# A change to a kernel

A Trainium2 kernel in raw Bass. Each change is traced through the code before it is run; then its result is given, and at the end why.

## The inputs

From the reference program:

~~~python
kernel_name = 'mk_metaformer_d4_conv_nhwc384_r4_c60a18'
~~~

The reference program's inputs, by name, type and shape:

~~~text
x: float32 [16, 16, 16, 96]
L0_conv_Wqkv: float32 [96, 288]
L0_conv_bqkv: float32 [288]
L0_conv_Wm: float32 [96, 96]
L0_conv_bm: float32 [96]
L0_conv_rel_table: float32 [49, 3]
L0_ffn_W1: float32 [384, 96]
L0_ffn_b1: float32 [384]
L0_ffn_W2: float32 [96, 384]
L0_ffn_b2: float32 [96]
L1_conv_w_qkv: float32 [96, 288]
L1_conv_w_out: float32 [96, 96]
L1_conv_b_out: float32 [96]
L1_ffn_gate_w: float32 [96, 4]
L1_ffn_gate_b: float32 [4]
L1_ffn_w1: float32 [4, 96, 384]
L1_ffn_b1: float32 [4, 384]
L1_ffn_w2: float32 [4, 384, 96]
L1_ffn_b2: float32 [4, 96]
L2_conv_w_pw1: float32 [96, 192]
L2_conv_star_scale: float32 [1]
L2_conv_star_bias: float32 [1]
L2_conv_w1: float32 [2, 8, 24, 24]
L2_conv_b1: float32 [2, 8, 24]
L2_conv_w2: float32 [2, 8, 24, 24]
L2_conv_b2: float32 [2, 8, 24]
L2_conv_w_pw2: float32 [192, 96]
L2_ffn_gate_w: float32 [96, 4]
L2_ffn_gate_b: float32 [4]
L2_ffn_w1: float32 [4, 96, 384]
L2_ffn_b1: float32 [4, 384]
L2_ffn_w2: float32 [4, 384, 96]
L2_ffn_b2: float32 [4, 96]
L3_conv_pwconv1_w: float32 [96, 192]
L3_conv_act1_scale: float32 [1]
L3_conv_act1_bias: float32 [1]
L3_conv_fc1_w: float32 [96, 24]
L3_conv_mlp_scale: float32 [1]
L3_conv_mlp_bias: float32 [1]
L3_conv_fc2_w: float32 [24, 768]
L3_conv_complex_weights: float32 [14, 8, 4, 2]
L3_conv_pwconv2_w: float32 [192, 96]
L3_ffn_gate_w: float32 [96, 4]
L3_ffn_gate_b: float32 [4]
L3_ffn_w1: float32 [4, 96, 384]
L3_ffn_b1: float32 [4, 384]
L3_ffn_w2: float32 [4, 384, 96]
L3_ffn_b2: float32 [4, 96]
~~~

## The kernel

This version passes the check below. Parts that the changes do not touch are left out, as marked.

~~~python
import numpy as np
import concourse.bass as bass
from concourse import mybir
from contextlib import ExitStack
F32 = mybir.dt.float32
F32R = mybir.dt.float32r
ALU = mybir.AluOpType
ACT = mybir.ActivationFunctionType
AX = mybir.AxisListType
P = 128
IMGS, HW, C = 16, 16, 96
TOK = IMGS * HW * HW
TILES = TOK // P
GT = 4
GROUPS = TILES // GT
GTOK = GT * P
HEADS, DH = 3, 32
# ... lines 18 to 36 left out
def program(nc, a, out):
    ctx = ExitStack()
    with ctx:
        def sb(name, shape, dt=F32):
            return ctx.enter_context(nc.sbuf_tensor(name, shape, dt))
        def sem(name):
            return ctx.enter_context(nc.semaphore(name))
        PS = ctx.enter_context(nc.psum_tensor("PS", [P, 8, 512], F32))
        def bank(i, n=512, rows=P):
            return PS[0:rows, i, 0:n]
        TB = bank(7, 512, C)
        GP = PS[:, 4, EXP * C:EXP * C + GT * EXP]
        X = sb("X", [P, TILES * C])
# ... lines 50 to 67 left out
        WV = [sb(f"WV{i}", [C + 1, C]) for i in range(2)]
# ... lines 69 to 73 left out
        V = sb("V", [P, GT, C])
# ... lines 75 to 138 left out
        BL, BK, BR = 8, 24, 32
# ... lines 140 to 163 left out
        XV = [xv0[:], hflat[0][:, 2304:2304 + GTOK]]
        XW = [xv0[0:C, :], PT[:].rearrange("p h t -> p (h t)")[0:C, GT * HEADS * 64:GT * HEADS * 64 + GTOK]]
        QB01, KB, VW = (5, 4), (4, 5), 6
# ... lines 167 to 195 left out
        tp_pe, hi_a, lo_v, xt_used = (sem(n) for n in ("tp_pe", "hi_a", "lo_v", "xt_used"))
        xu = [sem(f"x_updated{i}") for i in range(8)]
        q_pe, k_pe, q_a, k_a, v_a, s_pe, sc_r, sc_a, mx_v, sub_v, exp_a = (
            sem(n) for n in ("q_pe", "k_pe", "q_a", "k_a", "v_a", "s_pe", "sc_r", "sc_a", "mx_v", "sub_v", "exp_a"))
# ... lines 200 to 241 left out
        def has(g, n, least=0, most=GROUPS - 1):
            return not isinstance(g, int) or least <= g + n <= most
        HALF = (slice(0, P // 2), slice(P // 2, P))
        def after(eng, s, value):
            if not (isinstance(value, int) and value <= 0):
                eng.wait_ge(s, value)
        def chain(q):
            return sum(2 + 2 * (2 <= x < FG) for x in range(q))
        def scores(ka):
            if ka == 0:
                return PS[:, 5:6, 0:GT * HEADS * 32].rearrange("p b (u t h j) -> p (b u) t h j", u=2, t=2, h=HEADS)
            return PS[:, 2:5, 0:GT * 64].rearrange("p h (t j) -> p t h j", t=GT)
# ... lines 254 to 282 left out
        def _(sp):
            with nc.allow_non_contiguous_dma(reason="small weights"):
# ... lines 285 to 315 left out
                for _ in range(1):
# ... lines 317 to 345 left out
                    for k in range(2):
                        for r in range(2):
                            for h in range(2):
                                rows = slice(64 * h + BR * k, 64 * h + BR * k + BK)
                                for o in range(2):
                                    sp.dma_start(BW1[rows, :, r, 64 * o + BR * k:64 * o + BR * k + BK],
# ... lines 352 to 355 left out
                    for k in range(2):
                        for r in range(2):
                            for o in range(2):
                                rows, cols = (slice(64 * x + BR * k, 64 * x + BR * k + BK) for x in (r, o))
                                sp.dma_start(BW[1][rows, :, cols],
# ... lines 361 to 384 left out
            for g in range(GROUPS):
                sp.wait_ge(xu[7], g + 1)
# ... lines 387 to 390 left out
        def _(pool):
# ... lines 392 to 395 left out
            def normalise(m, eps, n, have, part, x, xn, turned, done):
                def rows(v):
# ... lines 398 to 410 left out
                pool.tensor_tensor(xn, x, rows(mean), ALU.subtract).then_inc(part, 1)
# ... lines 412 to 416 left out
                pool.tensor_tensor(xn, xn, rows(rs), ALU.mult).then_inc(done, 1)
# ... lines 418 to 425 left out
            def moe(phase, k, e):
                def body(g, p):
# ... lines 428 to 430 left out
                    if has(g, 0):
                        pool.wait_ge(gate_v, NGV * b + NGV)
                        after(pool, xu[phase], g)
# ... lines 434 to 445 left out
                    if has(g, 0):
# ... lines 447 to 449 left out
                        pool.tensor_tensor(x, x, GB[:, :, 0, :], ALU.add).then_inc(xu[phase], 1)
# ... lines 451 to 507 left out
        @block.scalar
        def _(act):
            with nc.allow_non_contiguous_dma(reason="small weights"):
                act.dma_start(ident[:], a["k_ident"]).then_inc(w_id, 16)
                act.dma_start(raw[0:C, 0:2 * C], a["L0_conv_Wqkv"][:, 0:2 * C]).then_inc(w_qkv, 16)
                act.dma_start(raw[C:C + 1, 0:2 * C], a["L0_conv_bqkv"].rearrange("(a n) -> a n", a=1)[:, 0:2 * C]).then_inc(w_qkv, 16)
                act.dma_start(BI[C:P], a["L0_conv_rel_table"]).then_inc(w_bias, 16)
                act.dma_start(bm0[C:P], a["k_bm0"]).then_inc(w_bias, 16)
                act.dma_start(bm1[C:P], a["k_bm1"]).then_inc(w_bias, 16)
                act.dma_start(raw[0:C, 2 * C:4 * C], a["L1_conv_w_qkv"][:, 0:2 * C]).then_inc(watt, 16)
                act.dma_start(WV[0][0:C, :], a["L0_conv_Wqkv"][:, 2 * C:3 * C]).then_inc(watt, 16)
                act.dma_start(WV[0][C:C + 1, :], a["L0_conv_bqkv"].rearrange("(a n) -> a n", a=1)[:, 2 * C:3 * C]).then_inc(watt, 16)
                act.dma_start(WV[1][0:C, :], a["L1_conv_w_qkv"][:, 2 * C:3 * C]).then_inc(watt, 16)
                act.dma_start(WM[0][0:C, :], a["L0_conv_Wm"]).then_inc(watt, 16)
                act.dma_start(WM[0][C:C + 1, :], a["L0_conv_bm"].rearrange("(a n) -> a n", a=1)).then_inc(watt, 16)
                act.dma_start(WM[1][0:C, :], a["L1_conv_w_out"]).then_inc(watt, 16)
                act.dma_start(WM[1][C:C + 1, :], a["L1_conv_b_out"].rearrange("(a n) -> a n", a=1)).then_inc(watt, 16)
            def prep_hi(m, p, ups=None):
                act.wait_ge(tp_pe, m + 1)
                if ups is None:
                    after(act, xt_used, m - 1)
                else:
                    act.wait_ge(up_pe, ups)
                act.activation(XH[p][0:C, :], turned(m), ACT.Copy).then_inc(hi_a, 1)
            def whole(m, p):
                after(act, xt_used, m - 1)
                act.activation(XV[p][0:C, :], turned(m), ACT.Copy).then_inc(xv_a, 1)
            def whole_gate(m, p):
                act.wait_ge(lo_v, m + 1)
                act.wait_ge(xt_used, m - 1)
                act.activation(XW[p], turned(m), ACT.Copy).then_inc(xv_a, 1)
            def ffn_hi(q):
                act.wait_ge(ft_pe, q + 1)
                act.activation(FH[0:C, :].rearrange("p (u n) -> p u n", u=2), PS[0:C, FT_BANKS[min(q, 1)], 0:3 * P], ACT.Copy)\
                   .then_inc(fh_a, 1)
            def ffn_out(q):
                act.wait_ge(fd_pe, 2 * q + 2)
                after(act, xu[1], q - 1)
                o = 3 if q < FG - 1 else 0
                act.activation(Y2[q % 2].rearrange("p (u t) c -> p u (t c)", u=2), PS[:, o:o + 2, 0:3 * C], ACT.Copy).then_inc(y2_a, 1)
            def attention(phase, ka):
                bs = 32 if ka == 0 else 64
                def body(g, p):
                    n, m = 8 * ka + g, 8 * ka + g
                    def copy_probs():
                        after(act, pv_pe, n)
                        for u in range(2):
                            act.wait_ge(ptp_pe, 2 * g + u + 1)
                            act.activation(PTC[:, u * 6 * bs:(u + 1) * 6 * bs], bank(u, 6 * bs), ACT.Copy).then_inc(pt_a, 1)
                    if ka == 1 and g == 0:
                        copy_probs()
                        prep_hi(m + 2, p)
                    if has(g, 2, 1) and not (ka == 1 and g == -1):
                        act.wait_ge(lo_v, m + 3)
                        whole(m + 2, p)
                    if has(g, 0) and ka == 1 and g > 0:
                        copy_probs()
                    if ka == 1 and g == GROUPS - 2:
                        whole_gate(m + 2, p)
                    if has(g, 1):
                        act.wait_ge(sub_v, n + 2)
                        act.activation(SC[:, 0:GT * HEADS * bs], SC[:, 0:GT * HEADS * bs], ACT.Exp).then_inc(exp_a, 1)
                    if ka == 1 and g == -1:
                        ffn_out(FG - 1)
                    def copy_keys():
                        after(act, s_pe, n + 2)
                        if ka == 1:
                            act.wait_ge(q_pe, n + 3)
                            act.activation(qT[0:C, :], bank(QB01[1], 512, C), ACT.Copy, scale=QSCALE).then_inc(q_a, 1)
                        act.wait_ge(k_pe, n + 3)
                        if ka == 1:
                            act.activation(KT[0:C, :], bank(KB[1], 512, C), ACT.Copy).then_inc(k_a, 1)
                        else:
                            for h in range(HEADS):
                                rows = slice(h * DH, (h + 1) * DH)
                                ins = act.activation(kT[rows, h, :], PS[rows, KB[0], :], ACT.Copy)
                            ins.then_inc(k_a, 1)
                            act.wait_ge(q_pe, n + 3)
                            act.activation(qT[0:C, :], bank(QB01[0], 512, C), ACT.Copy, scale=QSCALE).then_inc(q_a, 1)
                    if ka == 0 and has(g, 2):
# ... lines 588 to 593 stand in the diff
                                           PS[0:C, 0:2, 0:GTOK // 2].rearrange("c w (r q) -> c w r q", q=8), ACT.Copy).then_inc(ot_a, 1)
                        else:
                            act.activation(OT[0:C, :].rearrange("c (t q j) -> c q t j", t=GT, q=4),
                                           PS[0:C, 0:4, 0:GTOK // 4].rearrange("c q (t j) -> c q t j", t=GT), ACT.Copy).then_inc(ot_a, 1)
                    if ka == 1 and has(g, 2) and g > -2:
# ... lines 599 to 605 stand in the diff
                        ffn_hi(0)
                    if has(g, 3, 2, PREPS[phase]) and not (ka == 1 and g == -1):
                        prep_hi(m + 3, 1 - p)
                attention_walk(act, body, ka)
            act.wait_ge(bias_v, 2)
            act.wait_ge(ms_v, 1)
            for h in range(HEADS):
                ins = act.activation(kT[C:P, h, :].rearrange("p (r j) -> p r j", j=32),
                                     BI[C:P, h, :].unsqueeze(1).to_broadcast([P - C, GTOK // 32, 32]), ACT.Copy)
            ins.then_inc(bias_a, 1)
            prep_hi(0, 0)
            act.wait_ge(lo_v, 1)
            whole(0, 0)
            attention(0, 0)
            def ffn_y1(q, lo, hi):
                for j in range(lo, hi):
                    c, u = j // 2, j % 2
                    act.wait_ge(fu_pe, 6 * q + j + 1)
                    after(act, ge_a, 3 * (q - 1))
                    act.activation(Y1[q % 2][:, c, u * 3 * P:(u + 1) * 3 * P], bank(j % 3, 3 * P), ACT.Identity,
                                   bias=b1c[:, c:c + 1]).then_inc(y1_a, 1)
            def ffn_gelu(q, c):
                act.wait_ge(cl_v, 3 * q + c + 1)
                after(act, fd_pe, 2 * (q - 1))
                act.activation(YH[q % 2][:, c, :], Y1[q % 2][:, c, :], ACT.Gelu, scale=qs[:, 0:1]).then_inc(ge_a, 1)
            ffn_y1(0, 0, 6)
            ffn_hi(1)
            for q in range(FG - 1):
                ffn_y1(q + 1, 0, 3)
                ffn_gelu(q, 0)
                ffn_y1(q + 1, 3, 4)
                ffn_gelu(q, 1)
                ffn_y1(q + 1, 4, 5)
                if q > 0:
                    ffn_out(q - 1)
                ffn_y1(q + 1, 5, 6)
                ffn_gelu(q, 2)
                if q + 2 < FG:
                    ffn_hi(q + 2)
            prep_hi(8, 0)
            whole(8, 0)
            ffn_out(FG - 2)
            ffn_gelu(FG - 1, 0)
            ffn_gelu(FG - 1, 1)
            act.wait_ge(q_pe, 9)
            act.activation(qT[0:C, :], bank(2, 512, C), ACT.Copy, scale=QSCALE).then_inc(q_a, 1)
            act.wait_ge(k_pe, 9)
            act.activation(KT[0:C, :], bank(1, 512, C), ACT.Copy).then_inc(k_a, 1)
            ffn_gelu(FG - 1, 2)
            prep_hi(9, 1)
            whole(9, 1)
            attention(2, 1)
            def gelus(e, b, p, lo, hi):
                for c in GELUS[lo:hi]:
                    act.wait_ge(up_pe, CK * b + c + 1)
                    after(act, dn_pe, 4 * b - 4)
                    act.activation(H[p][:, c, :], bank(UB[c]), ACT.Gelu, bias=B1[e][:, c:c + 1]).then_inc(gelu_a, 1)
            def moe(phase, k, e):
                def body(g, p):
                    if opening(g) and e == 0:
                        whole_gate(8 * k + 1, 1)
                    if has(g, 1):
                        gelus(e, 8 * e + g + 1, 1 - p, 2 if opening(g) and e == 1 else 0, 3)
                    if has(g, 2, 2, PREPS[phase]):
                        prep_hi(8 * k + g + 2, p, CK * (8 * e + g + 1))
                    if has(g, 1):
                        gelus(e, 8 * e + g + 1, 1 - p, 3, 4)
                    if has(g, 2, 2):
                        whole_gate(8 * k + g + 2, p)
                    if has(g, 1):
                        gelus(e, 8 * e + g + 1, 1 - p, 4, CK)
                    if closing(g, phase) and phase == 3:
                        mix_relu(0, 3, -1)
                        mix_square(-1)
                        mix_spectrum(-1, 1)
                    if closing(g, phase) and phase == 5:
                        complex_weights()
                        routing_relu(0, 4)
                        mix_relu(1, 5, -1)
                        mix_star(-1, 0)
                        mix_star(-1, 1)
                        routing_exp(0, 4)
# ... lines 688 to 691 left out
            def mix_relu(kc, k, g):
# ... lines 693 to 696 left out
                for i in range(2):
                    if i == 1:
                        act.wait_ge(xt_used, 8 * k + g + 2)
# ... lines 700 to 715 left out
            def mix_spectrum(g, p):
                for n, j in enumerate(BY_IMAGE):
# ... lines 718 to 720 left out
                    act.activation(XP[1 - p][:, c, i, :, :], bank(dft_bank(g, j), 2 * FR).rearrange("p (r n) -> p r n", r=2), ACT.Copy,
# ... lines 722 to 725 left out
            def mix_image(g, p, i):
                act.wait_ge(dft_pe, 4 * (8 + g + 1) + 2 * i + 2)
                after(act, prod_v, 8 * g)
                act.activation(XF[1 - p][:, :, :, i, :], bank(dft3_bank(g, i), 512, C).rearrange("p (c r f) -> p c r f", c=2, r=2), ACT.Copy)\
                   .then_inc(xf_a, 2)
            def mix_out(kc, g):
# ... lines 732 to 734 left out
                act.activation(PF3, PS[:, PBK, 0:4 * C].rearrange("p (i n) -> p i n", i=2), ACT.Copy).then_inc(ps_a, 2)
# ... lines 736 to 772 left out
            def routing_hi(i, p):
                act.wait_ge(rt_pe, i + 1)
                after(act, w_pe, 4 * (i - 1))
                for row in (0, 64):
                    ins = act.activation(RT[p][row:row + NF, :, :].rearrange("p q c -> p (q c)"),
                                         bank(route_bank(i), 4 * C, NF), ACT.Copy)
                ins.then_inc(rt_h, 1)
            def complex_weights():
                for j in range(4):
                    act.wait_ge(cw_pe, j + 1)
                    act.activation(CW[:, 2 * j * HF:2 * (j + 1) * HF], bank(CWB[j], 2 * HF, NF), ACT.Copy,
# ... lines 784 to 813 left out
        def _(dve):
            dve.memset(kT[0:C], 0.0)
            for i in range(2):
                dve.memset(XH[i][C:C + 1, :].bitcast(F32), 1.0)
                dve.memset(XV[i][C:C + 1, :], 1.0)
# ... lines 819 to 827 left out
            def prep_stats(m, n, prev, this):
# ... lines 829 to 831 left out
                elif isinstance(prev, tuple):
# ... lines 833 to 849 left out
            def ffn_stats(q):
# ... lines 851 to 853 left out
                dve.wait_ge(xu[0], (q * FT + FT - 1) // GT + 1)
# ... lines 855 to 857 left out
            def ffn_lo(q):
                dve.wait_ge(fh_a, q + 1)
                dve.tensor_tensor(FL[0:C, :].rearrange("p (u n) -> p u n", u=2), PS[0:C, FT_BANKS[min(q, 1)], 0:3 * P],
# ... lines 861 to 895 left out
            def weight_means():
                dve.wait_ge(wt_pe, 3)
                dve.tensor_scalar(gmean[:, 0:FG], bank(3, FG), 1.0 / (gs1 * C), None, ALU.mult)
                dve.tensor_scalar(gmean[:, 8:8 + FG], PS[:, 3, 16:16 + FG], 1.0 / (gs2 * HID), None, ALU.mult).then_inc(wt_v, 1)
# ... lines 900 to 946 left out
            def scale_rows(q):
                n = columns(q).stop - columns(q).start
                dve.wait_ge(g_pe, 2 * q + 1)
                dve.tensor_reduce(gmx[0:n], PS[0:n, 7, 0:P], AX.X, ALU.max).then_inc(gm_v, 1)
# ... lines 951 to 953 left out
            def scales(q):
# ... lines 955 to 957 left out
                dve.tensor_scalar(qe[:, s], PS[:, 7, P:P + n], QEPS, 1.0 / QB, ALU.add, ALU.mult).then_inc(qs_v, 1)
# ... lines 959 to 969 left out
            def add_second(r):
                dve.tensor_scalar(Y2[r % 2], Y2[r % 2], ql[:, 1, 0:1], ql[:, 1, 1:2], ALU.min, ALU.max).then_inc(y2_v, 1)
                dve.wait_ge(y2_v, r + 1)
                dve.scalar_tensor_tensor(x6(r), Y2[r % 2], qs[:, 1:2], x6(r), ALU.mult, ALU.add).then_inc(xu[1], 1)
            def attention(phase, ka, prev):
# ... lines 975 to 984 left out
                upd = xu[phase]
# ... lines 986 to 1049 left out
            for q in range(FG):
                if q >= FG - 2:
                    dve.wait_ge(fxn_p, FG)
                    prep_stats(8 + q - (FG - 2), q - (FG - 2), (xu[1], q - (FG - 2) + 1), None)
# ... lines 1054 to 1074 left out
            prep_stats(10, 2, (xu[1], 2), None)
# ... lines 1076 to 1091 left out
            attention(2, 1, (xu[1], FG))
            def gating_head(b, m, b_layer):
                dve.wait_ge(xt_used, m + 1)
# ... lines 1095 to 1137 left out
            def moe(phase, k, e, pool_next=False):
                def body(g, p):
                    b, m = 8 * e + g, 8 * k + g
                    if closing(g, phase):
# ... lines 1142 to 1148 left out
                        prep_stats(m + 3, 2 + GROUPS, None, xu[phase])
# ... lines 1150 to 1162 left out
                    if has(g, 3, 2, PREPS[phase]):
                        prep_stats(m + 3, g + 3, xu[phase - 1], xu[phase])
# ... lines 1165 to 1191 left out
            def mixer2(g, p):
                m = 24 + g
                if has(g, 3, 2, PREPS[4]):
                    prep_stats(m + 3, g + 3, xu[3], xu[4])
# ... lines 1196 to 1218 left out
                if has(g, -1):
                    mix_x(0, g - 1, xu[4])
# ... lines 1221 to 1259 left out
            def mixer3(g, p):
# ... lines 1261 to 1272 left out
                if has(g, 1, 2):
                    routing_max(g + 1)
                if has(g, 3, 2, PREPS[6]):
                    prep_stats(m + 3, g + 3, xu[5], xu[6])
                if has(g, 1, 2):
                    routing_norm(g + 1)
                if has(g, 0):
                    products((0, 1))
                if has(g, 1):
                    mix_halves(1, g, 0)
                if prep:
                    prep_lo(m + 2, p, g + 2 if has(g, 2, 2) else None)
                if has(g, 0):
                    products((2, 3))
                if has(g, 1):
                    mix_halves(1, g, 1)
                if has(g, 1, 2):
                    routing_out(g + 1, 1 - p)
                if has(g, 2, 2):
                    routing_star(g + 2)
                if has(g, -1):
                    mix_x(1, g - 1, xu[6])
                if isinstance(g, int) and g == 0:
                    zero_rows(1, OF)
            mixer_walk(dve, mixer3, 0)
            moe(7, 6, 2)
        @block.tensor
        def _(pe):
            def three(o, wh, wl, xh, xl):
                pe.matmul(o, wh, xh, start=True, stop=False)
                pe.matmul(o, wh, xl, start=False, stop=False)
                return pe.matmul(o, wl, xh, start=False, stop=True)
            def terms(o, w, x, k):
                wh, wl = w
                xh, xl = x
                pe.matmul(o, wh[0:k], xh[0:k], start=True, stop=False)
                pe.matmul(o, wh[0:C], xl[0:C], start=False, stop=False)
                return pe.matmul(o, wl[0:k], xh[0:k], start=False, stop=True)
            def prep_turn(m, windows=False, extra=None):
                pe.wait_ge(xn_p, m + 1)
                after(pe, lo_v, m)
                if extra:
                    after(pe, *extra)
                for t in range(GT):
                    o = turned(m)[:, t * P:(t + 1) * P]
                    if windows:
                        o = o.rearrange("p (h r c) -> p r h c", h=2, r=8)
                    ins = pe.transpose(o, XN[:, t, :], ident[:])
                ins.then_inc(tp_pe, 1)
            def weight_turns():
                pe.wait_ge(wffn, 16 * 4)
                for c in range(CH):
                    ins = pe.transpose(PS[0:C, 1, c * P:(c + 1) * P], w1raw[:, c, :], ident[:])
                ins.then_inc(wt_pe, 1)
                for c in range(CH):
                    ins = pe.transpose(PS[:, 2, c * C:(c + 1) * C], w2raw[:, c * P:(c + 1) * P], ident[0:C, 0:C])
                ins.then_inc(wt_pe, 1)
            def weight_sums():
                pe.wait_ge(wt_v, 3)
                pe.matmul(PS[:, 3, 0:FG], onesf[0:C, :], gsum[0:C, 0:FG], start=True, stop=True)
                pe.matmul(PS[:, 3, 16:16 + FG], onesf[:], gsum2[:, 0:FG], start=True, stop=True).then_inc(wt_pe, 1)
            def ffn_turn(q):
                pe.wait_ge(fxn_p, q + 1)
                after(pe, fl_v, q)
                for t in range(FT):
                    ins = pe.transpose(PS[0:C, FT_BANKS[min(q, 1)].start + t // 3, (t % 3) * P:(t % 3 + 1) * P], FX[:, t, :], ident[:])
                ins.then_inc(ft_pe, 1)
            def ffn_up(q, j):
                c, u = j // 2, j % 2
                if j == 0:
                    pe.wait_ge(fl_v, q + 1)
                after(pe, y1_a, 6 * q + j - 2)
                w, us = W1B[0:C, c * P:(c + 1) * P], slice(u * 3 * P, (u + 1) * 3 * P)
                pe.matmul(bank(j % 3, 3 * P), w, FH[0:C, us], start=True, stop=False)
                pe.matmul(bank(j % 3, 3 * P), w, FL[0:C, us], start=False, stop=True).then_inc(fu_pe, 1)
            def head_scores():
                for t in range(GT):
                    for w, rows in enumerate(HALF):
                        ts = slice(t * P + w * 64, t * P + (w + 1) * 64)
                        for h in range(HEADS):
# ... lines 1353 to 1362 stand in the diff
                o = 3 if q < FG - 1 else 0
                if t == 0:
                    pe.wait_ge(ge_a, 3 * q + 3)
                    if q < FG - 1:
                        after(pe, y2_a, q)
                if t == 3 and q == FG - 1:
                    pe.wait_ge(k_a, 9)
                for c in range(CH):
                    for rows in HALF:
                        ins = pe.matmul(PS[rows, o + t // 3, (t % 3) * C:(t % 3 + 1) * C],
                                        YH[q % 2][:, c, t * P + rows.start:t * P + rows.stop],
                                        W2B[:, c, :], start=c == 0, stop=c == CH - 1)
                if t % 3 == 2:
                    ins.then_inc(fd_pe, 1)
            def maxima(q):
                lo, hi = 0 if q < FG else 1, 2 if q >= 2 else 1
                pe.wait_ge(gm_v, chain(q) + (hi - lo))
                after(pe, qs_v, 2 * q - 1)
                pe.transpose(PS[0:hi - lo, 7, 0:P], am1[:, lo:hi], ident[:]).then_inc(g_pe, 1)
            def spread(q):
                n = (2 if q >= 2 else 1) - (0 if q < FG else 1)
                pe.wait_ge(gm_v, chain(q + 1))
                if q < FG:
                    pe.matmul(PS[:, 7, P:P + n], onesf[:], gdg[:] if n == 2 else gmx[:], start=True, stop=True).then_inc(g_pe, 1)
                else:
                    pe.matmul(PS[:, 7, P:P + n], onesf[0:1, :], gmx[0:1, :], start=True, stop=True).then_inc(g_pe, 1)
            def first_products():
                x = XH[0], XL[0]
                def weights(i):
                    return WAh[1][:, i * C:(i + 1) * C], WAl[1][:, i * C:(i + 1) * C]
                pe.wait_ge(lo_v, 9)
                pe.wait_ge(y1_a, 6 * FG)
                terms(bank(2, 512, C), weights(0), x, C).then_inc(q_pe, 1)
                terms(bank(1, 512, C), weights(1), x, C).then_inc(k_pe, 1)
                values(1, XV[0], C)
            def attention(phase, ka):
                def weights(i):
                    return WAh[ka][:, i * C:(i + 1) * C], WAl[ka][:, i * C:(i + 1) * C]
                k = C + 1 if ka == 0 else C
                bs = 32 if ka == 0 else 64
                def body(g, p):
                    n, m = 8 * ka + g, 8 * ka + g
                    more = has(g, 1)
                    def turn_probs():
                        pe.wait_ge(v_a, n + 1)
                        pe.wait_ge(nrm_v, n + 1)
                        after(pe, ot_a, n)
                        for u in range(2):
                            for v in range(2 * HEADS):
                                for rows in HALF:
                                    o = (2 * HEADS * u + v) * bs
                                    ins = pe.matmul(PS[rows, u, v * bs:(v + 1) * bs], PFC[rows, o:o + bs], ident[rows, rows], start=True, stop=True)
                            ins.then_inc(ptp_pe, 1)
                    if ka == 1 and g == 0:
                        pe.wait_ge(y2_a, FG)
                        turn_probs()
                        prep_turn(m + 2, True, (qs_v, 2 * FG + 1))
                    if more and not (ka == 1 and isinstance(g, int) and g == -1):
                        pe.wait_ge(q_a, n + 2)
                        pe.wait_ge(k_a, n + 2)
                        if has(g, 0):
                            pe.wait_ge(sub_v, n + 1)
                        if isinstance(g, int) and g == -1:
                            if ka == 0:
                                pe.wait_ge(bias_v, 3)
                                pe.wait_ge(bias_a, 1)
                        if ka == 0:
                            for t in range(GT):
                                for w in range(P // bs):
                                    rows, ts = slice(w * bs, (w + 1) * bs), slice(t * P + w * bs, t * P + (w + 1) * bs)
                                    ins = pe.matmul(scores(0)[rows, t // 2, t % 2], qT[:, ts], kT[:, :, ts], start=True, stop=True)
                            ins.then_inc(s_pe, 1)
                        else:
                            head_scores()
                    if has(g, 0):
                        if ka == 1 and g > 0:
                            turn_probs()
                        if ka == 0:
                            pe.wait_ge(v_a, n + 1)
# ... lines 1442 to 1448 stand in the diff
                            for rows in HALF:
# ... lines 1450 to 1455 stand in the diff
                        if ka == 0:
                            terms(bank(KB[0], 512, C), weights(1), x, k).then_inc(k_pe, 1)
                        if more:
                            pe.wait_ge(sub_v, n + 2)
# ... lines 1460 to 1465 stand in the diff
                    if has(g, 0):
                        if ka == 1:
                            pe.wait_ge(pt_a, 2 * g + 2)
                        if not has(g, -1):
                            after(pe, ot_a, n)
                            if ka == 0:
                                pe.wait_ge(wt_v, 5)
                        for t in range(GT):
                            if ka == 1:
                                for w, keys in enumerate(HALF):
                                    for h in range(HEADS):
                                        rows = slice(h * DH, (h + 1) * DH)
                                        ins = pe.matmul(PS[rows, w, t * bs:(t + 1) * bs], V[keys, t, rows],
                                                        PTC[keys, (t * HEADS + h) * bs:(t * HEADS + h + 1) * bs], start=True, stop=True)
                            else:
                                for q in range(P // bs):
                                    keys = slice(q * bs, (q + 1) * bs)
                                    for h in range(HEADS):
                                        rows = slice(h * DH, (h + 1) * DH)
                                        ins = pe.matmul(PS[rows, q, t * bs:(t + 1) * bs], V[keys, t, rows],
                                                        PA[p][keys, (t * HEADS + h) * bs:(t * HEADS + h + 1) * bs], start=True, stop=True)
                        ins.then_inc(pv_pe, 1)
                    if ka == 0 and isinstance(g, int) and g == GROUPS - 2:
                        pe.wait_ge(k_a, GROUPS)
                        pe.wait_ge(sub_v, GROUPS)
                        ffn_turn(0)
                    if ka == 1 and has(g, 2) and g > -2:
                        keys_of()
                    if ka == 1 and g == 0:
                        maxima(FG + 1)
# ... lines 1496 to 1505 stand in the diff
                        weight_sums()
                    if ka == 1 and g == 0:
                        spread(FG + 1)
                    if has(g, 3, 2, PREPS[phase]) and not (ka == 1 and g == -1):
                        pe.wait_ge(xv_a, m + 3)
                        prep_turn(m + 3, ka == 1 and has(g, 3), (qs_v, 2 * (FG + 1) + 1) if ka == 1 and g == 0 else None)
                attention_walk(pe, body, ka)
            pe.wait_ge(w_id, 16)
            prep_turn(0)
            pe.wait_ge(split_v, 2)
            pe.wait_ge(ms_v, 1)
            attention(0, 0)
            pe.wait_ge(wt_v, 7)
            pe.wait_ge(ot_a, GROUPS)
            for j in range(3):
                ffn_up(0, j)
            pe.wait_ge(xu[0], GROUPS)
            ffn_turn(1)
            for j in range(3, 6):
                ffn_up(0, j)
            for q in range(FG - 1):
                if q > 0:
                    for t in range(3):
                        down(q - 1, t)
                maxima(q)
                ffn_up(q + 1, 0)
                spread(q)
                ffn_up(q + 1, 1)
                ffn_up(q + 1, 2)
                if q > 0:
                    for t in range(3, FT):
                        down(q - 1, t)
                for j in range(3, 6):
                    ffn_up(q + 1, j)
                if q + 2 < FG:
                    ffn_turn(q + 2)
            pe.wait_ge(fl_v, FG)
            prep_turn(8, True)
            down(FG - 2, 0)
            down(FG - 2, 1)
            maxima(FG - 1)
            down(FG - 2, 2)
            spread(FG - 1)
            for t in range(3, FT):
                down(FG - 2, t)
            first_products()
            prep_turn(9, True)
            pe.wait_ge(y2_a, FG - 1)
            pe.wait_ge(q_a, 9)
            pe.wait_ge(k_a, 9)
            head_scores()
            down(FG - 1, 0)
            down(FG - 1, 1)
            maxima(FG)
            down(FG - 1, 2)
            spread(FG)
            for t in range(3, FT):
                down(FG - 1, t)
            attention(2, 1)
            def up(phase, k, e, busy, b, p, lo, hi, turned=None, copied=None):
                for c in range(lo, hi):
                    if isinstance(b, int) and b == 8 * e:
                        if c == busy:
                            pe.wait_ge(xu[phase - 1], GROUPS if e == 0 else GROUPS - 1)
                        if c == 5:
                            pe.wait_ge(lo_v, 8 * k + 2)
                            pe.wait_ge(xv_a, 8 * e + 18)
                    if c == 11 and turned is not None:
                        pe.wait_ge(lo_v, turned)
                        if copied is not None:
                            pe.wait_ge(xv_a, copied)
                        if phase == 5 and isinstance(b, int) and b - 8 * e + 1 >= GROUPS:
                            pe.wait_ge(pool_v, b - 8 * e + 2 - GROUPS)
                    after(pe, gelu_a, CK * b + (GELUS.index(c - 6) + 1 if c >= 6 else GELUS.index(c + 6) + 1 - CK))
                    j, i = (x for x in range(3) if x != c % 3)
                    cs = slice(c * P, (c + 1) * P)
                    pe.matmul(bank(UB[c]), M1h[e][:, cs], XS[p][j], start=True, stop=False)
                    pe.matmul(bank(UB[c]), M1l[e][:, cs], XS[p][i], start=False, stop=False)
                for c in range(lo, hi):
                    rows, cs = slice(c % 3 * 32, c % 3 * 32 + 32), slice(c * P, (c + 1) * P)
                    pe.matmul(bank(UB[c]), M1h[e][rows, cs], XL[p][rows, :], start=False, stop=True).then_inc(up_pe, 1)
            def gate(e, b, p):
                after(pe, gate_v, NGV * b - NGV + 1)
                pe.wait_ge(xv_a, b + 17)
                for t in range(GT):
                    for rows in HALF:
                        ins = pe.matmul(GP[rows, t * EXP:(t + 1) * EXP], XW[p][:, t * P + rows.start:t * P + rows.stop], GWr[e][0:C],
                                        start=True, stop=True)
                ins.then_inc(xt_used, 1)
# ... lines 1595 to 1599 left out
            def moe(phase, k, e, busy):
                def down(b, g, p, t):
                    Y = bank(4 + t % 2, EXP * C)
                    if t == 0:
                        if isinstance(g, int) and g == 0:
                            pe.wait_ge(xu[phase - 1], GROUPS)
# ... lines 1606 to 1608 left out
                    for x in range(EXP):
                        for c in range(CH):
                            j = x * CH + c
                            for rows in (slice(0, P // 2), slice(P // 2, P)):
                                ins = pe.matmul(Y[rows, x * C:(x + 1) * C], H[p][:, j, t * P + rows.start:t * P + rows.stop],
# ... lines 1614 to 1663 left out
            def mix_h(kc, k, g, p):
                m = 8 * k + g
                pe.wait_ge(lo_v, m + 2)
                for t in range(GT):
                    ts = slice(t * P, (t + 1) * P)
                    ins = three(PS[:, h_bank(kc, g, t // 2), (t % 2) * WID[kc]:(t % 2 + 1) * WID[kc]], XH[1 - p][0:C, ts], XL[1 - p][0:C, ts],
# ... lines 1670 to 1672 left out
                ins.then_inc(xt_used, 1)
            def mix_dft(kc, g, images=BY_IMAGE):
                s = 8 * kc + g + 1
                for j in images:
# ... lines 1677 to 1682 left out
                    else:
                        o, x, f, w = PS[0:C, dft3_bank(g, i), 4 * c * HF:4 * (c + 1) * HF], HA, FD3, C
# ... lines 1685 to 1689 left out
            def mix_channels(kc, g, p):
                if kc == 1 and isinstance(g, int) and g == 0:
                    pe.wait_ge(pad_v, 1)
                for i in range(2):
                    if kc == 1:
                        pe.wait_ge(y_p, 4 * g + 2 * i + 2)
                    for n in range(2):
                        for c in range(2):
                            w = OF[p][:, c, i, n * P:(n + 1) * P] if kc == 1 else OU[:, c, i, n, 0:P]
                            for rows in HALF:
                                ins = pe.matmul(PS[rows, PBK, (2 * i + n) * C:(2 * i + n + 1) * C], w[:, rows], PO[kc][:, c, :],
# ... lines 1701 to 1711 left out
            def first_mlp(g, p):
                for c in range(2):
                    for r in range(2):
                        for h in range(2):
                            rows = slice(64 * h, 64 * h + 64)
                            ins = pe.matmul(bank(B1B[2 * c + h], 2 * FR), BW1[rows, c, r, :], XP[p][rows, c, :, r, :],
# ... lines 1718 to 1720 left out
            def second_mlp():
                for c in range(2):
                    for r in range(2):
                        for h in range(2):
                            ins = pe.matmul(PS[64 * h:64 * h + 64, B2B[2 * c + r], 0:2 * FR], BW[1][:, 2 * c + h, 64 * r:64 * r + 64],
# ... lines 1726 to 1792 left out
            def mixer3(g, p):
# ... lines 1794 to 1796 left out
                if has(g, 1):
                    if isinstance(g, int) and g == 0:
                        pe.wait_ge(comb_v, 8 * GROUPS)
                    elif has(g, 0):
# ... lines 1801 to 1897 left out
    both = np.stack([inv2, inv2 * np.array([1, -1])[:, None, None]], 0)
    k["k_idft"] = both.reshape(2, 2, P, P).transpose(2, 1, 0, 3).reshape(P, 4, P)
    return {n: np.ascontiguousarray(v, dtype=np.float32) for n, v in k.items()}
def bias_rows(table):
    c = np.stack(np.meshgrid(np.arange(4), np.arange(4), indexing="ij")).reshape(2, -1)
    d = (c[:, :, None] - c[:, None, :] + 3).transpose(1, 2, 0)
    rows = table[d[..., 0] * 7 + d[..., 1]].transpose(0, 2, 1)
    return np.ascontiguousarray(np.tile(rows, (2, 1, 2)))
# ... lines 1906 to 1918 left out
~~~

## The check

Each version is built for the chip and then run in the instruction-level simulator with its race detector on. The run must end, and the outputs must be finite and agree with the reference within bounds. A version can fail by a data race, a semaphore race, a deadlock, NaN or inf, wrong values, a read of memory that it has not written, or a refusal by the build. The simulator fills memory that was never written with NaN and refuses most reads of bytes that still belong to an earlier tile.

## Change 1, to the kernel above

~~~diff
--- before.py
+++ after.py
@@ -588,6 +588,9 @@
                         copy_keys()
                     if has(g, 0):
                         act.wait_ge(pv_pe, n + 1)
+                        if ka == 1 and has(g, 1):
+                            act.wait_ge(xt_used, m + 2)
+                            act.activation(V[:].rearrange("p t c -> p (t c)"), bank(KB[1], GT * C), ACT.Copy).then_inc(v_a, 1)
                         after(act, wo_pe, n)
                         if ka == 1:
                             act.activation(OT[0:C, :].rearrange("c (r w q) -> c w r q", w=2, q=8),
@@ -599,7 +602,7 @@
                         copy_keys()
                     if ka == 0 and isinstance(g, int) and g == -2:
                         prep_hi(1, 1)
-                    if has(g, 1):
+                    if has(g, 1) and (ka == 0 or g == -1):
                         act.wait_ge(xt_used, m + 2)
                         act.activation(V[:].rearrange("p t c -> p (t c)"), bank(VW, GT * C), ACT.Copy).then_inc(v_a, 1)
                     if ka == 0 and isinstance(g, int) and g == GROUPS - 2:
@@ -1353,10 +1356,10 @@
                             hs = slice(h * DH, (h + 1) * DH)
                             ins = pe.matmul(scores(1)[rows, t, h], qT[hs, ts], KT[hs, ts], start=True, stop=True)
                 ins.then_inc(s_pe, 1)
-            def values(ka, x, k):
+            def values(ka, x, k, vw=VW):
                 for t in range(GT):
                     for rows in HALF:
-                        ins = pe.matmul(PS[rows, VW, t * C:(t + 1) * C], x[0:k, t * P + rows.start:t * P + rows.stop], WV[ka][0:k, :],
+                        ins = pe.matmul(PS[rows, vw, t * C:(t + 1) * C], x[0:k, t * P + rows.start:t * P + rows.stop], WV[ka][0:k, :],
                                         start=True, stop=True)
                 ins.then_inc(xt_used, 1)
             def down(q, t):
@@ -1442,7 +1445,9 @@
                         if ka == 0:
                             pe.wait_ge(tr_v, g + 1)
                     if has(g, -1):
-                        if not has(g, 0):
+                        if ka == 1:
+                            after(pe, xu[phase], g - 1)
+                        elif not has(g, 0):
                             pe.wait_ge(xu[phase], g - 1)
                         pe.wait_ge(ot_a, n)
                         for t in range(GT):
@@ -1450,6 +1455,8 @@
                                 ins = pe.matmul(PS[rows, 6, t * C:(t + 1) * C], OT[:, t * P + rows.start:t * P + rows.stop],
                                                 WM[ka][:], start=True, stop=True)
                         ins.then_inc(wo_pe, 1)
+                    if ka == 1 and more and g > -1:
+                        values(1, XV[1 - p], k, KB[1])
                     def keys_of():
                         x = XH[p], XL[p]
                         pe.wait_ge(lo_v, m + 3)
@@ -1460,6 +1467,8 @@
                         terms(bank(QB01[ka], 512, C), weights(0), x, k).then_inc(q_pe, 1)
                         if ka == 1:
                             pe.wait_ge(xv_a, m + 3)
+                            if g > -1:
+                                pe.wait_ge(v_a, n + 2)
                             terms(bank(KB[1], 512, C), weights(1), x, k).then_inc(k_pe, 1)
                     if ka == 0 and has(g, 2):
                         keys_of()
@@ -1496,10 +1505,10 @@
                     if ka == 0 and isinstance(g, int) and g == -2:
                         weight_turns()
                         prep_turn(1, extra=(xv_a, 1))
-                    if more and not (ka == 1 and isinstance(g, int) and g == -1):
+                    if more and ka == 0:
                         if has(g, -1):
                             pe.wait_ge(xu[phase], g)
-                        elif ka == 0:
+                        else:
                             pe.wait_ge(watt, 16 * 8)
                         values(ka, XV[1 - p], k)
                     if ka == 0 and isinstance(g, int) and g == -1:
~~~

### Trace

1. The hunks, in order.
- Scalar, `has(g, 0)` block: for `ka == 1 and has(g, 1)`, after `pv_pe >= n + 1`, a wait `xt_used >= m + 2` and a copy of bank `KB[1]` = 5 into `V`, incrementing `v_a`.
- Scalar, old copy from `VW` = 6: now only for `ka == 0 or g == -1`.
- Tensor `values`: a parameter `vw`, default 6.
- Tensor, output projection into bank 6: for `ka == 1` a wait `xu[phase] >= g - 1` on every trip.
- Tensor: `values(1, XV[1 - p], k, KB[1])` is issued after the projection, for `more and g > -1`.
- `keys_of`: a wait `v_a >= n + 2` before the key product into bank 5, for `g > -1`.
- Tensor, old `values` at the end of the trip: now only `ka == 0`. Its `xu[phase] >= g` wait leaves phase 2 with it.

2. Tensor order for `ka == 1`, trip g, n = m = 8 + g. At g = 0 it starts with `turn_probs` and `prep_turn(10)`. Then come `head_scores` for g+1 (banks 2 to 4), `turn_probs` if g > 0 (banks 0 and 1), projection of g-1 (bank 6), `values` of g+1 (bank 5), PV of g (banks 0 and 1), and `keys_of` for g+2 (q in bank 4, k in bank 5). The `ka == 0` call of `keys_of` stands before PV, but the `ka == 1` call stands after it.

3. Does the new `values` overwrite keys in bank 5 that are still unread? At g = 0 the keys of chunk 9 went there in trip -1. Scalar's `copy_keys` reads them and makes `k_a` 10. Tensor has already passed `pe.wait_ge(k_a, n + 2)` = 10 under the same `more` condition. At g = 3 the wait is 13, and at g = 6 it is 16. Both match the copy of chunk g+1, so that access is ordered.

4. Is `XV[1 - p]` full when it is read? Trip g needs chunk m+1, which is `xv_a` m+2. The previous trip's `keys_of` waited `xv_a >= (m - 1) + 3` = m+2. For g = 0 that is 10, and 10 copies cover chunks 0 to 9. For g = 6, trip 5 has `has(5, 2)` true and waits 15, which covers chunk 14 + 1 - 1 only if counted from one: m at g = 6 is 14, the needed chunk is 15, so the needed count is 16.

5. Correction of step 4's last figure: trip 5 has m = 13 and waits `xv_a >= m + 3` = 16, not 15. Sixteen copies cover chunks 0 to 15. Trip g = 6 is the last with `more`, so every new read is covered.

6. Can `XV` be overwritten early now that `xt_used` rises earlier? `whole(m+2, p)` waits `xt_used >= m + 1`, which is `values` of chunk m, and that matmul group is itself the reader. `prep_hi(m+3, 1 - p)` waits `xt_used >= m + 2` and replaces `XH` of chunk m+1. Its last printed reader is `keys_of` in trip g-1, issued before `values` of trip g. The Trainium skill's tensor engine page states that matmuls start and complete in program order, so the later increment covers the earlier reads. `whole_gate(16, p)` at g = 6 waits 15, which is `values` of chunk 14, issued in trip 5. These orderings hold.

7. Does the copy into `V` overtake its reader? `V` of chunk g is read by PV of trip g, whose last matmul raises `pv_pe` to n+1. Scalar waits that value before the copy. The consumer of the new `V` is PV of trip g+1, behind `turn_probs` with `v_a >= (n + 1) + 1`. Counts: phase 0 gives 8, trip -1 gives 9, trips 0 to 6 give 10 to 16. Trip 0 asks 9, trip 3 asks 12, trip 7 asks 16. They agree.

8. Is there a cycle through the new `v_a` wait? At g = 0 `keys_of` waits `v_a >= 10`. Scalar reaches that copy after `copy_probs` (needs `ptp_pe`, issued earlier), `prep_hi(10)` (`prep_turn(10)` was issued at the head of trip 0), the exponent (`sub_v >= n + 2`, fed by the scores already issued), `pv_pe >= 9` and `xt_used >= 10`. Tensor issues both of these before `keys_of`. Scalar's `copy_keys` for q and k follows the V copy, so V does not wait for keys. In a middle trip, g = 3, `whole(13)` waits `lo_v >= 14`, which `keys_of` itself also waits for. `copy_probs` at g = 3 waits `ptp_pe` 7 and 8 from `turn_probs`, issued before. The printed waits form no cycle.

9. Does PV starve? It waits `pt_a >= 2g + 2`, raised by `copy_probs`, which Scalar runs before the V copy. The projection waits `ot_a >= n`, the OT copy of the previous trip. That OT copy follows the V copy of trip g-1, whose `xt_used` was issued before PV of g-1. The OT copy of trip g waits `wo_pe >= n`, issued ahead of PV of g. This closes.

10. Does the key product overwrite V data in bank 5? `v_a >= n + 2` is exactly the copy of chunk g+1 in the same trip. At g = -1 the wait is absent, and correctly so: `first_products` put chunk 8's V in bank 6 through the default `vw`, and bank 5 had no V. At g = 6 and 7 `has(g, 2)` is false and no keys follow. Trip 7's `turn_probs` waits `v_a >= 16` before Tensor goes on to later phases, so bank 5 is read out before then.

11. Bank 6 without the removed wait. The projection of g-1 overwrites that of g-2. `xu[phase] >= g - 1` counts chunks 0 to g-2 as updated, the same meaning as the old tail wait. At g = 1 the threshold is 0 and `after` emits nothing. Bank 6 then last held chunk 8's V, read by the copy that made `v_a` 9, and `turn_probs` of trip 0 waited for 9. At g = 2 it asks 1, and at trip 8, 7. The DVE code that increments `xu[2]` is left out. The old code let `values` reuse bank 6 on that same increment.

12. Does the removed `xu` wait protect anything else? After attention, `up` at e = 0 waits `xu[phase - 1] >= GROUPS` at the busy bank, and `down` waits the same. The old tail wait ran only through trip 6, so the end of the phase had no more protection before. Hidden DVE waits are not judged.

13. PSUM sharing. The skill's PSUM page makes any two engines in one bank and quadrant a collision. Scalar reading bank 5 meets only Tensor on banks 0, 1, 4 and 6, because the key product is held by `v_a`. Each half goes to different quadrants, and every matmul of `values` is a complete start-and-stop group, so cleared bits lose no partial sum. Width is 4 × 96 = 384 fp32, within 512. Scalar may read PSUM and write SBUF, so the operands are legal.

14. Dynamic indices: `g > -1` and `g == -1` sit under `ka == 1`, beside unchanged comparisons such as `g > -2` evaluated there. For `ka == 0` the new conditions short-circuit before comparing g, and the projection keeps its old `elif`.

15. Forecast: every moved access has a matching wait, and the bank alternates k, V, k under `k_a` and `v_a`. The riskiest new access is the V product into bank 5. It is closed by `pe.wait_ge(k_a, n + 2)` before it and `pe.wait_ge(v_a, n + 2)` after it. The remaining risk lies in the omitted DVE lines. A pass is expected.

Verdict before the run: it passes the check (chance of passing: 88 in 100).

### Result

The version passed the check. It also gave the right result on a Trainium2 chip.

## Why change 1 passed

A near version failed with a data race:

~~~text
PsumBankConflict: PSUM bank conflict (core 0): DVE READ(PS) and the earlier PE WRITE(PS) both use PSUM bank 2, partitions 0-31, and nothing orders them: the earlier instruction is PE instruction #1117 and engine DVE is only synchronized with PE instructions through #1114.
Prior Instruction I-8921 :  PE Matmult out=[dt.float32@PS_set+1376:[[4096, 64], [1, 96]]] in=[dt.float32@WV1_set:[[96, 96], [1, 96]], dt.float32@H0_set+2432:[[6144, 96], [1, 64]]] start_tensor_calc=True stop_tensor_calc=True tile_size=(128, 64) tile_position=(0, 0) 
[cut]
~~~

From that version to this one:

~~~diff
--- before.py
+++ after.py
@@ -589,4 +589,7 @@
                     if has(g, 0):
                         act.wait_ge(pv_pe, n + 1)
+                        if ka == 1 and has(g, 1):
+                            act.wait_ge(xt_used, m + 2)
+                            act.activation(V[:].rearrange("p t c -> p (t c)"), bank(KB[1], GT * C), ACT.Copy).then_inc(v_a, 1)
                         after(act, wo_pe, n)
                         if ka == 1:
@@ -600,10 +603,7 @@
                     if ka == 0 and isinstance(g, int) and g == -2:
                         prep_hi(1, 1)
-                    if has(g, 1):
+                    if has(g, 1) and (ka == 0 or g == -1):
                         act.wait_ge(xt_used, m + 2)
-                        if ka == 1 and g > -1:
-                            act.activation(V[:].rearrange("p (b t) c -> p b (t c)", b=2), PS[:, 2:4, 256:256 + 2 * C], ACT.Copy).then_inc(v_a, 1)
-                        else:
-                            act.activation(V[:].rearrange("p t c -> p (t c)"), bank(VW, GT * C), ACT.Copy).then_inc(v_a, 1)
+                        act.activation(V[:].rearrange("p t c -> p (t c)"), bank(VW, GT * C), ACT.Copy).then_inc(v_a, 1)
                     if ka == 0 and isinstance(g, int) and g == GROUPS - 2:
                         ffn_hi(0)
@@ -1357,9 +1357,8 @@
                             ins = pe.matmul(scores(1)[rows, t, h], qT[hs, ts], KT[hs, ts], start=True, stop=True)
                 ins.then_inc(s_pe, 1)
-            def values(ka, x, k, apart=False):
+            def values(ka, x, k, vw=VW):
                 for t in range(GT):
                     for rows in HALF:
-                        o = PS[rows, 2 + t // 2, 256 + t % 2 * C:256 + (t % 2 + 1) * C] if apart else PS[rows, VW, t * C:(t + 1) * C]
-                        ins = pe.matmul(o, x[0:k, t * P + rows.start:t * P + rows.stop], WV[ka][0:k, :],
+                        ins = pe.matmul(PS[rows, vw, t * C:(t + 1) * C], x[0:k, t * P + rows.start:t * P + rows.stop], WV[ka][0:k, :],
                                         start=True, stop=True)
                 ins.then_inc(xt_used, 1)
@@ -1458,5 +1457,5 @@
                         ins.then_inc(wo_pe, 1)
                     if ka == 1 and more and g > -1:
-                        values(1, XV[1 - p], k, True)
+                        values(1, XV[1 - p], k, KB[1])
                     def keys_of():
                         x = XH[p], XL[p]
@@ -1469,4 +1468,6 @@
                         if ka == 1:
                             pe.wait_ge(xv_a, m + 3)
+                            if g > -1:
+                                pe.wait_ge(v_a, n + 2)
                             terms(bank(KB[1], 512, C), weights(1), x, k).then_inc(k_pe, 1)
                     if ka == 0 and has(g, 2):
~~~

The risk is where the early V product of chunk g+1 lands while other engines still read PSUM. Here it goes to bank `KB[1]` = 5. The keys of chunk g+1 in that bank are out first, since the Tensor queue passed `pe.wait_ge(k_a, n + 2)` before `head_scores`. The next key product into bank 5 is held by the new `pe.wait_ge(v_a, n + 2)`. Scalar copies V after `xt_used >= m + 2`, before its `copy_keys` of that trip.

The near version put V at `PS[rows, 2 + t // 2, 256 + ...]`, beside the scores in banks 2 to 4. The message names a Tensor write at PS+1376 with `WV1` as moving operand: 1376 = 2·512 + 256 + 96, bank 2, t = 1. The DVE read of bank 2 is likely the score reader of `scores(1)`, whose lines are left out; the message does not name its instruction. Different columns did not help, because the rule, in the message and on the PSUM page, goes by bank and quadrant. In that version no printed wait between `head_scores` and `values` follows the DVE's reading. Bank 5 has only Scalar as its printed reader in this phase, and `k_a` and `v_a` order it.

The trace in hindsight. The forecast was right. Steps 3 and 10 decided it: `k_a` before the V product, `v_a` after it. Step 4's "waits 15" is false; trip 5 has m = 13 and waits m + 3 = 16, as step 5 corrects. Step 11's "At trip 8, 7" is right: `ka == 1` with g - 1 = 7. Step 6's "`whole_gate(16, p)` at g = 6 waits 15" is right: m + 2 = 16, less 1.

Step 13 says Scalar on bank 5 "meets only Tensor on banks 0, 1, 4 and 6"; false: at g = 0 `maxima(FG + 1)` follows `keys_of` with no wait on `k_a`, so it may write bank 7 while `copy_keys` reads bank 5. Step 14's "its old `elif`" is false: the old line was `if not has(g, 0):`, and the change made it an `elif`. Step 1's "on every trip" is too wide: the wait stands under `has(g, -1)`, and at g = 1 `after` emits nothing, as step 11 says.

Steps 11 and 12 rested on left-out DVE lines for `xu`; the clean run settles those doubts for the simulator, and the separate chip run gave the right result.

To carry over. When a matmul output moves to another PSUM bank, list every engine that still reads any column of that bank and quadrant, and find the wait before the write and the wait before the next reuse; disjoint columns do not separate them.
